# A change to a kernel

A Trainium2 kernel in raw Bass. Each change is traced through the code before it is run; then its result is given, and at the end why.

## The inputs

The reference program's inputs, by name, type and shape:

~~~text
x: float32 [64, 128, 512]
ctx_2048: float32 [64, 128, 512]
L0_attn_Wq: float32 [512, 512]
L0_attn_bq: float32 [512]
L0_attn_Wk: float32 [512, 512]
L0_attn_bk: float32 [512]
L0_attn_Wv: float32 [512, 512]
L0_attn_bv: float32 [512]
L0_attn_Wo: float32 [512, 512]
L0_attn_bo: float32 [512]
L0_xattn_Wi: float32 [1536, 16]
L0_xattn_bi: float32 [16]
L0_xattn_Wf: float32 [1536, 16]
L0_xattn_bf: float32 [16]
L0_xattn_ln_scale: float32 [512]
L0_ffn_select_weight: float32 [8, 512, 8]
L0_ffn_select_mean_diff: float32 [8, 512]
L0_ffn_imp_center: float32 [8]
L0_ffn_imp_slope: float32 [8]
L0_ffn_lora_update: float32 [8, 512, 8]
L0_ffn_lora_degen: float32 [8, 512, 8]
L0_ffn_bias_w: float32 [8, 512]
L0_ffn_debias_w: float32 [8, 512]
~~~

## The kernel

This version passes the check below. Parts that the changes do not touch are left out, as marked.

~~~python
from collections import namedtuple
from contextlib import ExitStack
import concourse.bass as bass
from concourse import mybir
ALU = mybir.AluOpType
ACT = mybir.ActivationFunctionType
AX_X = mybir.AxisListType.X
F32 = mybir.dt.float32
F32R = mybir.dt.float32r
BF16 = mybir.dt.bfloat16
P = 128
NT = 64
E = 512
CH = E // P
H = 16
D = E // H
HD = D + 1
G = 16
GW = 32 + H
NX = 8
NR = 8
NW = 2 * NX * NR + NX
NL = NX * NR + NX
# ... lines 24 to 30 stand in the diff
        self.k, self.regs, self.dma, self.u = k, regs, dma, u
    def older(self, n):
        return Tile(self.k - n, self.regs, self.dma, self.u)
    def parity(self):
        return self.k % 2
    def real(self):
        return self.regs is not None or 0 <= self.k < NT
    def index(self):
        return self.k if self.u is None else self.u * 2 + self.k
def upto(tile, back=0):
    if tile.regs is None:
        return min(max(tile.k + 1 - back, 0), NT)
    return tile.regs[tile.k + 1 - back]
def upto_quarter(tile, j):
    if tile.regs is None:
        return 4 * tile.k + j + 1
    return tile.regs[("quarter", 4 * tile.k + j + 1)]
def landed(tile, pieces):
    if tile.dma is None:
        return 16 * pieces * (tile.k // 2 + 1)
    return tile.dma[(pieces, tile.k // 2 + 1)]
def stored(tile):
    return 16 * tile.k if tile.dma is None else tile.dma[("out", tile.k)]
def bass_decoder(nc, x, ctx, wq, wk, wv, wo, bqkv, bo, rope, ident, mask_l, mask_r, head_rows,
                 w_gate, b_gate, ln_scale, w_expert, debias, degen, expert_rows, out):
    with ExitStack() as stack:
# ... lines 57 to 60 left out
        w_high = [sb(f"w{n}_high", [P, CH, E], F32R) for n in "qkvo"]
        w_low = [sb(f"w{n}_low", [P, CH, E], F32R) for n in "qkvo"]
        bias3 = sb("bias3", [P, 3 * E], BF16)
        bias_mid = sb("bias_mid", [1, 3 * E], BF16)
        ones_bf = sb("ones_bf", [P, P], BF16)
        ones_f = sb("ones_f", [P, P])
        bo_sb = sb("bo_sb", [P, E])
        id_sb = sb("id_sb", [P, P])
# ... lines 69 to 74 left out
        lns_sb = sb("lns_sb", [P, E])
        wx_sb = sb("wx_sb", [P, CH, NW])
        debias_sb = sb("debias_sb", [P, CH, NX])
        wx_prod = sb("wx_prod", [P, CH, NW])
        wx_shift = sb("wx_shift", [P, NW])
        degen_sb = sb("degen_sb", [NL, E])
        xrow_sb = sb("xrow_sb", [P, 3, NX])
        half_neg = sb("half_neg", [P, H])
        zeros = sb("zeros", [H, P])
        xb = [sb(f"xb{i}", [P, E]) for i in range(2)]
        xr = [sb(f"xr{i}", [P, E]) for i in range(2)]
        x_high = sb("x_high", [P, CH, P], F32R)
        x_low = sb("x_low", [P, CH, P], F32R)
        QT = sb("QT", [P, E])
        KT = sb("KT", [P, E])
        VT = sb("VT", [P, E])
        VG = sb("VG", [P, CH, P])
# ... lines 92 to 96 left out
        O_high = sb("O_high", [P, E], F32R)
        O_low = sb("O_low", [P, E], F32R)
        r1 = sb("r1", [P, E])
# ... lines 100 to 103 left out
        x1 = [sb(f"x1_{i}", [P, E]) for i in range(2)]
        cb = [sb(f"cb{i}", [P, E]) for i in range(2)]
# ... lines 106 to 120 left out
        Dx = [sb(f"Dx{i}", [P, 4, CH, P]) for i in range(2)]
# ... lines 122 to 127 left out
        sq = sb("sq", [P, H, D])
# ... lines 129 to 131 left out
        r2 = sb("r2", [P, E])
# ... lines 133 to 136 left out
        x2 = [sb(f"x2_{i}", [P, E]) for i in range(2)]
# ... lines 138 to 140 left out
        fz = sb("fz", [P, 2 * NX * NR])
        fz2 = sb("fz2", [P, NX, NR])
        f_sc = sb("f_sc", [P, NX])
        f_n1 = sb("f_n1", [P, NX])
        f_n2 = sb("f_n2", [P, NX])
        f_n3 = sb("f_n3", [P, NX])
        f_s = sb("f_s", [P, NX])
        f_u = sb("f_u", [P, NX])
        f_v = sb("f_v", [P, NX])
        f_e = sb("f_e", [P, NX])
        f_e1 = sb("f_e1", [P, NX])
        gate = sb("gate", [P, NX])
        g_max = sb("g_max", [P, 1])
        g_key = sb("g_key", [P, NX])
        g_kmax = sb("g_kmax", [P, 1])
        g_rest = [sb(f"g_rest{i}", [P, 1]) for i in range(2)]
        L = sb("L", [P, NL])
        LT = sb("LT", [NL, P])
        y3 = [sb(f"y3_{i}", [P, E]) for i in range(2)]
        st3 = sb("st3", [P, 6])
        mv3 = sb("mv3", [P, 2])
        ve3 = sb("ve3", [P, 1])
        rs3 = sb("rs3", [P, 1])
# ... lines 164 to 171 stand in the diff
            x1T_ps x1T_sb cT_ps cT_sb c1_ps c1_sb gate_ps gs_sb gabs_sb gexp_sb gln_sb logf_sb
            Fs_sb a_sb M_sb FM_sb aT_ps acol_sb QK_ps H_ps Hs_sb sq_sb
            hn0_sb hn1_sb hn2_sb hnn_sb hvar_sb hve_sb hrs_sb y1_sb y2_sb r2_sb
            st2_sb mv2_sb ve2_sb rs2_sb x2_sb rs2sq_sb
# ... lines 176 to 195 stand in the diff
            (xrow_sb[:], expert_rows.unsqueeze(0).broadcast_to([P, 3, NX])),
        ]
        CONST_IN = 16 * len(consts)
        def flat(t):
            return t[:].rearrange("p w v n -> p (w v n)")
        def chunks(t):
            return t[:].rearrange("p c n -> p (c n)")
        def edge(eng, t, *pairs):
            if t.regs is None:
                for semaphore, back in pairs:
                    eng.wait_ge(semaphore, upto(t, back))
        def steps(eng, step, stop=NT):
            for k in range(PEEL):
                step(Tile(k))
            with eng.Fori(PEEL // 2, stop // 2) as u:
                regs = {k: eng.snap(u * 2 + k) for k in range(-LAGS - 2, 3)}
                dma = {(n, k): eng.snap(u * (16 * n) + 16 * n * k) for n in (1, 4) for k in range(-1, 2)}
                dma |= {("out", k): eng.snap(u * 32 + 16 * k) for k in range(-LAGS, 2)}
                for k in range(2):
                    step(Tile(k, regs, dma, u))
            for k in range(stop, NT + LAGS):
                step(Tile(k))
        x_v = x.rearrange("b (u v w) e -> b w v u e", v=4, w=4)
# ... lines 219 to 226 stand in the diff
                    sp.dma_start(rows, x_v[t.index(), w]).then_inc(
                        s.x_in[t.parity()], 16)
            def load_res(t):
                sp.dma_start(xr[t.parity()][:], x[t.index()]).then_inc(s.r_in[t.parity()], 16)
            def load_ctx(t):
                sp.dma_start(cb[t.parity()][:], ctx[t.index()]).then_inc(s.c_in[t.parity()], 16)
            def store(t):
                sp.wait_ge(s.yo_sb, upto(t))
                sp.dma_start(out[t.index()], yo[:]).then_inc(s.y_out, 16)
            def spread_M(t):
                sp.wait_ge(s.M_sb, upto(t))
                edge(sp, t, (s.Dx_sb[3], 2))
                sp.dma_start(m_dram[t.parity()], M_row[:]).then_inc(s.m_out, 16)
                sp.wait_ge(s.m_out, stored(t.older(-1)))
# ... lines 241 to 251 stand in the diff
                if n2.real():
                    sp.wait_ge(s.xT_ps, upto(n2, 2))
                    load_x(n2)
                if n1.real():
                    sp.wait_ge(s.cT_ps, upto(n1, 2))
                    load_ctx(n1)
                    sp.wait_ge(s.r1_sb, upto(n1, 2))
                    load_res(n1)
                if f.real():
                    store(f)
                if c.real():
                    spread_M(c)
            steps(sp, step, NT - 2)
            sp.wait_ge(s.y_out, 16 * NT)
        @block.tensor
        def _(pe):
            mm = nc.tensor.matmul
            def transposes(dst, src):
                for c in range(CH):
                    last = nc.tensor.transpose(dst[:, c * P:(c + 1) * P], src[:, c * P:(c + 1) * P], id_sb[:])
                return last
            def bias(b, n):
                mm(bank[b][:], ones_bf[:], bias3[:, n * E:(n + 1) * E], start=True, stop=False)
            def product(b, high, low, n, first):
                for c in range(CH):
                    mm(bank[b][:], high[:, c, :], w_high[n][:, c, :], start=first and c == 0, stop=False)
                    mm(bank[b][:], high[:, c, :], w_low[n][:, c, :], start=False, stop=False)
                for c in range(CH):
                    last = mm(bank[b][:], low[:, c, :], w_high[n][:, c, :], start=False, stop=c == CH - 1)
                return last
            def p_xT(t):
                pe.wait_ge(s.x_in[t.parity()], landed(t, 4))
# ... lines 284 to 301 stand in the diff
            def p_VG(t):
                pe.wait_ge(s.VT_sb, upto(t))
                edge(pe, t, (s.QT_sb, 0), (s.fn1_sb, 4))
                transposes(bank[4], VT).then_inc(s.VG_ps, 1)
            def a_S(t):
                for j in range(4):
                    pe.wait_ge(s.C_sb[j], upto(t, 2))
                edge(pe, t, (s.QT_sb, 0), (s.KT_sb, 0), (s.Ohigh_sb, 1), (s.Olow_sb, 1))
                for w in range(4):
                    mm(quad[:, w, 0:P], pair_l[:], pair_r[:], start=True, stop=True, skip_group_check=True)
                for v in range(4):
                    for c in range(4):
                        cols = slice(v * P + 32 * c, v * P + 32 * c + 32)
                        for w in range(4):
                            rows = slice(32 * w, 32 * w + 32)
                            last = mm(quad[32 * c:32 * c + 32, w, 32 * v:32 * v + 32], QT[rows, cols], KT[rows, cols],
                                      start=False, stop=True, skip_group_check=True, tile_position=(32 * w, 32 * c))
                last.then_inc(s.S_ps, 1)
            def a_O(t):
                pe.wait_ge(s.pads_set, PADS)
                pe.wait_ge(s.PT_sb, upto(t))
                pe.wait_ge(s.VG_sb, upto(t))
                edge(pe, t, (s.sub_sb, 0), *[(s.C_sb[j], 2) for j in range(4)])
                for v in range(4):
                    for w in range(4):
                        for c in range(4):
                            rows = slice(32 * c, 32 * c + 32)
                            last = mm(quad[32 * w:32 * w + 32, c, 32 * v:32 * v + 32], VG[rows, v, 32 * w:32 * w + 32],
                                      PT[rows, w, v, :], start=True, stop=True, skip_group_check=True,
# ... lines 331 to 336 stand in the diff
                low = O_low[:].rearrange("p (c n) -> p c n", n=P)
                product(5, high, low, 3, True).then_inc(s.proj_ps, 1)
            def m_cT(t):
                pe.wait_ge(s.c_in[t.parity()], landed(t, 1))
                edge(pe, t, (s.xlow_sb, 0), (s.r1_sb, 1), (s.x1T_sb, 1))
                transposes(bank[5], cb[t.parity()]).then_inc(s.cT_ps, 1)
            def m_c1(t):
                edge(pe, t, (s.cT_sb, 0), (s.gs_sb, 0), (s.Hs_sb, 1))
                for c in range(CH):
                    last = mm(bank[7][:, c * P:(c + 1) * P], cT[t.parity()][:, c, :], center[:], start=True, stop=True)
                last.then_inc(s.c1_ps, 1)
            def m_x1T(t):
                pe.wait_ge(s.x1_sb, upto(t))
                edge(pe, t, (s.cT_sb, 0), (s.xlow_sb, -1), (s.r1_sb, 0))
                transposes(bank[5], x1[t.parity()]).then_inc(s.x1T_ps, 1)
            def m_gate(t):
                pe.wait_ge(s.x1T_sb, upto(t))
                edge(pe, t, (s.cT_sb, 0), (s.c1_sb, 1), (s.Hs_sb, 2))
                for n in range(CH):
                    mm(bank[7][0:GW, 0:P], wg_sb[:, 0, n, :], x1T[t.parity()][:, n, :], start=(n == 0), stop=False)
                for n in range(CH):
                    last = mm(bank[7][0:GW, 0:P], wg_ctx[:, n, :], cT[t.parity()][:, n, :], start=False,
                              stop=(n == CH - 1))
                last.then_inc(s.gate_ps, 1)
            def m_aT(t):
                pe.wait_ge(s.pads_set, PADS)
# ... lines 363 to 365 left out
                nc.tensor.transpose(bank[6][:, 0:H], a_row[:], id_sb[0:H, 0:H])
                nc.tensor.transpose(bank[6][:, H:2 * H], FM[:], id_sb[0:H, 0:H]).then_inc(s.aT_ps, 1)
            def m_QK(t):
                for j in range(3):
                    pe.wait_ge(s.Dm_sb[j], upto(t))
                edge(pe, t, (s.x1T_sb, 0), (s.cT_sb, 0), (s.sub_sb, -1), (s.Ohigh_sb, -1), (s.Olow_sb, -1))
                for n in range(CH):
                    for j in range(4):
                        rows = slice(32 * j, 32 * j + 32)
                        last = mm(quad[:, j, n * P:(n + 1) * P], cT[t.parity()][rows, n, :], x1T[t.parity()][rows, n, :],
                                  start=True, stop=True)
                last.then_inc(s.QK_ps, 1)
            def m_H(t):
                pe.wait_ge(s.LT_sb, upto(t, 3))
                for j in range(4):
                    pe.wait_ge(s.C_sb[j], upto(t))
                edge(pe, t, (s.c1_sb, 0), (s.acol_sb, 0), (s.y3_sb, 4), (s.x2T_sb, 2), (s.KT_sb, -2), (s.gs_sb, -1))
                for h in range(H):
                    last = mm(bank[6 + h // 8][:, (h % 8) * HD:(h % 8 + 1) * HD], Dx[t.parity()][:, h % 4, h // 4, :],
                              c1[:, h, :], start=True, stop=True)
                last.then_inc(s.H_ps, 1)
            def x_x2T(t):
                pe.wait_ge(s.x2_sb, upto(t))
                edge(pe, t, (s.Hs_sb, -1), (s.acol_sb, -2), (s.y3_sb, 2), (s.KT_sb, -3), (s.LT_sb, 2))
                transposes(bank[6], x2[t.parity()]).then_inc(s.x2T_ps, 1)
            def x_F(t):
                pe.wait_ge(s.x2T_sb, upto(t))
                pe.wait_ge(s.QT_sb, upto(t, -4))
                edge(pe, t, (s.VT_sb, -3), (s.VG_sb, -3))
                for c in range(CH):
                    last = mm(bank[4][:, 0:NW], x2T[:, c, :], wx_sb[:, c, :], start=(c == 0), stop=(c == CH - 1))
                last.then_inc(s.F_ps, 1)
            def x_LT(t):
                pe.wait_ge(s.L_sb, upto(t))
                pe.wait_ge(s.KT_sb, upto(t, -5))
                edge(pe, t, (s.Hs_sb, -2), (s.acol_sb, -3), (s.y3_sb, 1), (s.x2T_sb, -1))
                nc.tensor.transpose(bank[6][0:NL, 0:P], L[:], id_sb[:]).then_inc(s.LT_ps, 1)
            def x_Y(t):
# ... lines 404 to 420 stand in the diff
                    a_S(b)
                if d.real():
                    m_H(d)
                if b.real():
                    p_v(b)
                    m_cT(b)
                if c.real():
                    m_aT(c)
                    m_c1(c)
                if b.real():
                    p_VG(b)
                if g.real():
                    x_Y(g)
                if a.real():
                    p_xT(a)
# ... lines 436 to 455 left out
        def _(act):
            go = nc.scalar.activation
            def p_xT(t):
                act.wait_ge(s.xT_ps, upto(t))
                edge(act, t, (s.q_ps, 1), (s.k_ps, 1), (s.v_ps, 1))
                go(chunks(x_high), bank[5][:], ACT.Copy).then_inc(s.xhigh_sb, 1)
            def p_VG(t):
                act.wait_ge(s.VG_ps, upto(t))
                edge(act, t, (s.O_ps, 1))
                go(chunks(VG), bank[4][:], ACT.Copy).then_inc(s.VG_sb, 1)
            def a_exp(t):
                act.wait_ge(s.sub_sb, upto(t))
                edge(act, t, (s.sum_sb, 1), (s.PT_sb, 1))
                go(flat(ex), flat(ex), ACT.Exp).then_inc(s.ex_sb, 1)
            def a_O(t):
                act.wait_ge(s.O_ps, upto(t))
                edge(act, t, (s.proj_ps, 1))
                go(O_high[:].rearrange("p (g c n) -> p c g n", c=4, n=2),
                   quad[:, :, 0:P].rearrange("p c (g n) -> p c g n", n=2), ACT.Copy).then_inc(s.Ohigh_sb, 1)
            def m_cT(t):
                act.wait_ge(s.cT_ps, upto(t))
                edge(act, t, (s.c1_ps, 2), (s.gate_ps, 2), (s.QK_ps, 2))
                go(chunks(cT[t.parity()]), bank[5][:], ACT.Copy).then_inc(s.cT_sb, 1)
            def m_c1(t):
                act.wait_ge(s.c1_ps, upto(t))
                edge(act, t, (s.H_ps, 1))
                go(c1[:, :, 0:D], bank[7][:].rearrange("p (h d) -> p h d", d=D), ACT.Copy).then_inc(s.c1_sb, 1)
            def m_x1T(t):
                act.wait_ge(s.x1T_ps, upto(t))
                edge(act, t, (s.gate_ps, 2), (s.QK_ps, 2))
                go(chunks(x1T[t.parity()]), bank[5][:], ACT.Copy).then_inc(s.x1T_sb, 1)
            def m_gs(t):
                act.wait_ge(s.gate_ps, upto(t))
                edge(act, t, (s.gabs_sb, 1), (s.logf_sb, 1), (s.a_sb, 1))
                go(gs[:], bank[7][0:GW, 0:P], ACT.Identity, bias=bg_sb[:]).then_inc(s.gs_sb, 1)
            def m_softplus(t):
                act.wait_ge(s.gabs_sb, upto(t))
                go(g_exp[32:GW, :], g_abs[32:GW, :], ACT.Exp).then_inc(s.gexp_sb, 1)
                act.wait_ge(s.gexp_sb, upto(t))
                edge(act, t, (s.logf_sb, 1))
                go(g_ln[32:GW, :], g_exp[32:GW, :], ACT.Ln, bias=1.0).then_inc(s.gln_sb, 1)
            def m_acol(t):
                act.wait_ge(s.aT_ps, upto(t))
                edge(act, t, (s.hn0_sb, 2))
                go(a_col[t.parity()][:], bank[6][:, 0:H], ACT.Copy)
                go(eFM[t.parity()][:], bank[6][:, H:2 * H], ACT.Exp, scale=-1.0).then_inc(s.acol_sb, 1)
            def m_Dx(t, j):
# ... lines 503 to 506 left out
                for n in range(CH):
                    h = 4 * n + j
                    last = go(Dx[t.parity()][:, j, n, :], Mb[t.parity()][:, h, :], ACT.Exp,
                              bias=a_col[t.parity()][:, h:h + 1], scale=-1.0)
                last.then_inc(s.Dx_sb[j], 1)
            def m_Hs(t):
                act.wait_ge(s.H_ps, upto(t))
                edge(act, t, (s.hn1_sb, 1), (s.y1_sb, 1))
                for m in range(2):
                    last = go(Hs[:, 8 * m:8 * m + 8, :], bank[6 + m][:, 0:8 * HD].rearrange("p (h d) -> p h d", d=HD),
                              ACT.Copy)
                last.then_inc(s.Hs_sb, 1)
            def r_sq(t):
                act.wait_ge(s.Hs_sb, upto(t))
                edge(act, t, (s.hvar_sb, 1))
                go(sq[:], Hs[:, :, 0:D], ACT.Square).then_inc(s.sq_sb, 1)
            def x_x2T(t):
                act.wait_ge(s.x2T_ps, upto(t))
                edge(act, t, (s.F_ps, 1))
                go(chunks(x2T), bank[6][:], ACT.Copy).then_inc(s.x2T_sb, 1)
            def x_exp(t):
                act.wait_ge(s.fv_sb, upto(t))
                edge(act, t, (s.fe1_sb, 1))
                go(f_e[:], f_v[:], ACT.Exp, scale=-1.0).then_inc(s.fe_sb, 1)
            def x_LT(t):
                act.wait_ge(s.LT_ps, upto(t))
# ... lines 533 to 549 stand in the diff
                    x_exp(f)
                if b.real():
                    m_cT(b)
                if c.real():
# ... lines 554 to 560 stand in the diff
                if c.real():
                    m_c1(c)
                    m_Dx(c, 2)
                    m_Dx(c, 0)
                    m_Dx(c, 1)
                if e.real():
                    x_x2T(e)
                if c.real():
                    m_Dx(c, 3)
                if b.real():
                    m_x1T(b)
                    m_gs(b)
                    m_softplus(b)
                if f.real():
                    x_LT(f)
# ... lines 576 to 581 left out
        def _(pool):
            tt = nc.gpsimd.tensor_tensor
            def p_xres(t):
                pool.wait_ge(s.r_in[t.parity()], landed(t, 1))
                pool.wait_ge(s.r1_sb, upto(t, 2))
                tt(xr[t.parity()][:], xr[t.parity()][:], bo_sb[:], ALU.add).then_inc(s.xres_sb, 1)
            def a_scale(t):
                pool.wait_ge(s.rec_sb, upto(t))
                tt(ex[:], ex[:], w_rec[:].unsqueeze(3).broadcast_to([P, 4, 4, 32]), ALU.mult).then_inc(s.exn_sb, 1)
            def m_mask(t, j):
                pool.wait_ge(s.pads_set, PADS)
                pool.wait_ge(s.Dx_sb[j], upto(t))
                nc.gpsimd.affine_select(Dx[t.parity()][:, j], Dx[t.parity()][:, j], compare_op=ALU.is_ge, fill=0.0, base=0,
                                        pattern=[[0, CH], [1, P]],
                                        channel_multiplier=-1).then_inc(s.Dm_sb[j], 1)
            def r_pow(t):
                pool.wait_ge(s.hve_sb, upto(t))
                edge(pool, t, (s.y1_sb, 1))
                tt(h_rs[:], h_ve[:], half_neg[:], ALU.pow).then_inc(s.hrs_sb, 1)
            def r_y2(t):
                pool.wait_ge(s.y1_sb, upto(t))
                tt(r2[:], r2[:], lns_sb[:], ALU.mult).then_inc(s.y2_sb, 1)
            def r_r2(t):
                pool.wait_ge(s.y2_sb, upto(t))
                edge(pool, t, (s.x1_sb, 0))
                tt(r2[:], r2[:], x1[t.parity()][:], ALU.add).then_inc(s.r2_sb, 1)
            def rsqrt(t, ve, rs, ve_sem, rs_sem, used):
# ... lines 609 to 623 stand in the diff
                    p_xres(a)
                if c.real():
                    m_mask(c, 0)
                    m_mask(c, 1)
                if d.real():
                    r_r2(d)
                if b.real():
                    rsqrt(b, ve1, rs1, s.ve1_sb, s.rs1_sb, s.x1_sb)
                if c.real():
                    m_mask(c, 3)
                if a.real():
                    a_scale(a)
                if d.real():
                    rsqrt(d, ve2, rs2, s.ve2_sb, s.rs2_sb, s.x2_sb)
                if c.real():
# ... lines 639 to 647 left out
        def _(dve):
            tt = nc.vector.tensor_tensor
            ts = nc.vector.tensor_scalar
            stt = nc.vector.scalar_tensor_tensor
            red = nc.vector.tensor_reduce
            def turn(dst, b):
                return nc.vector.transpose(dst[:].rearrange("p (g h n) -> p h g n", h=H, n=2), bank[b][:])
            def p_QT(t):
                dve.wait_ge(s.q_ps, upto(t))
                edge(dve, t, (s.S_ps, 1))
                turn(QT, 4).then_inc(s.QT_sb, 1)
# ... lines 659 to 666 left out
            def p_low(t):
                dve.wait_ge(s.xhigh_sb, upto(t))
                edge(dve, t, (s.q_ps, 1), (s.k_ps, 1), (s.v_ps, 1))
                tt(chunks(x_low), bank[5][:], chunks(x_high), ALU.subtract).then_inc(s.xlow_sb, 1)
# ... lines 671 to 674 left out
            def a_sub(t):
                dve.wait_ge(s.max_sb, upto(t))
                edge(dve, t, (s.PT_sb, 1))
                tt(ex[:], scores, neg_max[:].unsqueeze(3).broadcast_to([P, 4, 4, 32]), ALU.add).then_inc(s.sub_sb, 1)
# ... lines 679 to 689 left out
            def a_low(t):
                dve.wait_ge(s.Ohigh_sb, upto(t))
                edge(dve, t, (s.proj_ps, 1))
                tt(O_low[:].rearrange("p (g c n) -> p c g n", c=4, n=2),
                   quad[:, :, 0:P].rearrange("p c (g n) -> p c g n", n=2),
                   O_high[:].rearrange("p (g c n) -> p c g n", c=4, n=2), ALU.subtract).then_inc(s.Olow_sb, 1)
            def norm_stats(t, r, st, mv, ve, st_sem, mv_sem, ve_sem):
                edge(dve, t, (ve_sem, 1))
                nc.vector.bn_stats(st[:], r[:]).then_inc(st_sem, 1)
                dve.wait_ge(s.pads_set, PADS)
# ... lines 700 to 702 left out
                ts(ve[:], mv[:, 1:2], LN_EPS, None, ALU.add).then_inc(ve_sem, 1)
            def a_r1(t):
                dve.wait_ge(s.proj_ps, upto(t))
                dve.wait_ge(s.xres_sb, upto(t))
                tt(r1[:], bank[5][:], xr[t.parity()][:], ALU.add).then_inc(s.r1_sb, 1)
# ... lines 708 to 711 left out
            def a_x1(t):
                dve.wait_ge(s.rs1_sb, upto(t))
                edge(dve, t, (s.r2_sb, 2), (s.x1T_ps, 2))
                ts(x1[t.parity()][:], r1[:], mv1[:, 0:1], rs1[:], ALU.subtract, ALU.mult).then_inc(s.x1_sb, 1)
            def m_abs(t):
                dve.wait_ge(s.gs_sb, upto(t))
                edge(dve, t, (s.gexp_sb, 1))
                stt(out=g_abs[32:GW, :], in0=gs[32:GW, :], scalar=-1.0, in1=gs[32:GW, :], op0=ALU.mult,
                    op1=ALU.min).then_inc(s.gabs_sb, 1)
            def m_scan(t):
                dve.wait_ge(s.gln_sb, upto(t))
                stt(out=log_f[:], in0=gs[32:GW, :], scalar=0.0, in1=g_ln[32:GW, :], op0=ALU.min,
                    op1=ALU.subtract).then_inc(s.logf_sb, 1)
# ... lines 725 to 729 left out
                tt(a_row[:], gs[0:H, :], Fs[:], ALU.subtract).then_inc(s.a_sb, 1)
                dve.wait_ge(s.a_sb, upto(t))
                if t.regs is not None or t.k >= 1:
# ... lines 733 to 736 left out
                tt(FM[:], Fs[:], M_row[:], ALU.add).then_inc(s.FM_sb, 1)
            def m_C(t, j):
                dve.wait_ge(s.QK_ps, upto(t))
                dve.wait_ge(s.Dm_sb[j], upto(t))
                stt(out=Dx[t.parity()][:, j], in0=quad[:, j, :].rearrange("p (c n) -> p c n", n=P),
                    scalar=float(D) ** -0.5, in1=Dx[t.parity()][:, j], op0=ALU.mult, op1=ALU.mult).then_inc(s.C_sb[j], 1)
            def r_norm(t):
                dve.wait_ge(s.Hs_sb, upto(t))
                dve.wait_ge(s.acol_sb, upto(t))
                stt(out=h_n0[:], in0=Hs[:, :, D], scalar=-1.0, in1=eFM[t.parity()][:], op0=ALU.mult,
                    op1=ALU.max).then_inc(s.hn0_sb, 1)
                dve.wait_ge(s.hn0_sb, upto(t))
                tt(h_n1[:], Hs[:, :, D], h_n0[:], ALU.max).then_inc(s.hn1_sb, 1)
                dve.wait_ge(s.hn1_sb, upto(t))
                ts(h_n2[:], h_n1[:], ML_EPS, 1e18, ALU.add, ALU.min).then_inc(s.hn2_sb, 1)
                dve.wait_ge(s.hn2_sb, upto(t))
                stt(out=h_nn[:], in0=h_n2[:], scalar=ML_EPS, in1=h_n2[:], op0=ALU.mult, op1=ALU.mult).then_inc(s.hnn_sb, 1)
            def r_var(t):
# ... lines 755 to 759 left out
                stt(out=h_ve[:], in0=h_var[:], scalar=1.0 / D, in1=h_nn[:], op0=ALU.mult, op1=ALU.add).then_inc(s.hve_sb, 1)
            def r_y(t):
                dve.wait_ge(s.hrs_sb, upto(t))
                dve.wait_ge(s.x2_sb, upto(t, 1))
                tt(r2[:].rearrange("p (h d) -> p h d", d=D), Hs[:, :, 0:D],
                   h_rs[:].unsqueeze(2).broadcast_to([P, H, D]), ALU.mult).then_inc(s.y1_sb, 1)
# ... lines 766 to 769 left out
            def r_x2(t):
                dve.wait_ge(s.rs2_sb, upto(t))
                tt(rs2sq[:], rs2[:], rs2[:], ALU.mult).then_inc(s.rs2sq_sb, 1)
                dve.wait_ge(s.y3_sb, upto(t, 2))
                edge(dve, t, (s.x2T_ps, 2))
                ts(x2[t.parity()][:], r2[:], mv2[:, 0:1], rs2[:], ALU.subtract, ALU.mult)
                dve.wait_ge(s.rs2sq_sb, upto(t))
                ts(x2sq[t.parity()][:], mv2[:, 1:2], rs2sq[:], float(E), ALU.mult, ALU.mult).then_inc(s.x2_sb, 1)
            nw = NX * NR
            def x_shift(t):
                dve.wait_ge(s.F_ps, upto(t))
                edge(dve, t, (s.L_sb, 1), (s.fn2_sb, 1))
                tt(fz[:], bank[4][:, 0:2 * nw], wx_shift[:, 0:2 * nw], ALU.subtract).then_inc(s.fz_sb, 1)
                stt(out=f_n1[:], in0=bank[4][:, 2 * nw:NW], scalar=-2.0, in1=wx_shift[:, 2 * nw:NW],
                    op0=ALU.mult, op1=ALU.add).then_inc(s.fn1_sb, 1)
            def x_choose(t):
                dve.wait_ge(s.fz_sb, upto(t))
                tt(fz2[:], fz[:, 0:nw].rearrange("p (n r) -> p n r", r=NR),
                   fz[:, 0:nw].rearrange("p (n r) -> p n r", r=NR), ALU.mult).then_inc(s.fz2_sb, 1)
                dve.wait_ge(s.fn1_sb, upto(t))
                dve.wait_ge(s.x2_sb, upto(t))
                ts(f_n2[:], f_n1[:], x2sq[t.parity()][:], None, ALU.add).then_inc(s.fn2_sb, 1)
# ... lines 792 to 796 left out
                tt(f_s[:], f_sc[:], f_n3[:], ALU.mult).then_inc(s.fs_sb, 1)
                dve.wait_ge(s.fs_sb, upto(t))
                tt(f_u[:], f_s[:], xrow_sb[:, 0, :], ALU.subtract).then_inc(s.fu_sb, 1)
                dve.wait_ge(s.fu_sb, upto(t))
                edge(dve, t, (s.fe_sb, 1))
                tt(f_v[:], f_u[:], xrow_sb[:, 1, :], ALU.mult).then_inc(s.fv_sb, 1)
            def x_gate(t):
                dve.wait_ge(s.fe_sb, upto(t))
                ts(f_e1[:], f_e[:], 1.0, None, ALU.add).then_inc(s.fe1_sb, 1)
# ... lines 806 to 810 left out
                stt(out=g_key[:], in0=gate[:], scalar=g_max[:], in1=xrow_sb[:, 2, :], op0=ALU.is_equal,
                    op1=ALU.mult).then_inc(s.gkey_sb, 1)
                edge(dve, t, (s.y3_sb, 2))
                ts(g_rest[t.parity()][:], g_max[:], -1.0, 2.0, ALU.mult, ALU.add)
# ... lines 815 to 818 left out
                ts(L[:, nw:NL], g_key[:], g_kmax[:], g_max[:], ALU.is_equal, ALU.mult).then_inc(s.oh_sb, 1)
                dve.wait_ge(s.oh_sb, upto(t))
                tt(L[:, 0:nw].rearrange("p (n r) -> p n r", r=NR),
                   fz[:, nw:2 * nw].rearrange("p (n r) -> p n r", r=NR),
                   L[:, nw:NL].unsqueeze(2).broadcast_to([P, NX, NR]), ALU.mult).then_inc(s.L_sb, 1)
            def x_y3(t):
                dve.wait_ge(s.Y_ps, upto(t))
                dve.wait_ge(s.x2_sb, upto(t))
                edge(dve, t, (s.yo_sb, 2))
                stt(out=y3[t.parity()][:], in0=x2[t.parity()][:], scalar=g_rest[t.parity()][:], in1=bank[6][:],
                    op0=ALU.mult, op1=ALU.add).then_inc(s.y3_sb, 1)
            def x_stats(t):
                dve.wait_ge(s.y3_sb, upto(t))
                edge(dve, t, (s.rs3_sb, 1))
                norm_stats(t, y3[t.parity()], st3, mv3, ve3, s.st3_sb, s.mv3_sb, s.ve3_sb)
            def x_yo(t):
                dve.wait_ge(s.rs3_sb, upto(t))
                dve.wait_ge(s.y_out, stored(t))
                ts(yo[:], y3[t.parity()][:], mv3[:, 0:1], rs3[:], ALU.subtract, ALU.mult).then_inc(s.yo_sb, 1)
# ... lines 838 to 844 stand in the diff
            dve.wait_ge(s.center_set, 3)
            for n in range(2):
                row = slice(32 * n, 32 * n + 1)
                nc.vector.memset(pair_l[row, :].rearrange("p (g n) -> p g n", n=2)[:, :, n], 1.0).then_inc(s.center_set, 1)
                last = nc.vector.memset(pair_r[row, :].rearrange("p (g n) -> p g n", n=2)[:, :, 1 - n], -1e30)
# ... lines 850 to 864 stand in the diff
                tt(bias_rest[n], bias_in[n], bias3[0:1, cols], ALU.subtract).then_inc(s.bias_step, 1)
                dve.wait_ge(s.bias_step, 5 * n + 2)
                nc.vector.tensor_copy(bias_mid[:, cols], bias_rest[n]).then_inc(s.bias_step, 1)
# ... lines 868 to 894 stand in the diff
                if f.real():
                    x_choose(f)
                if b.real():
                    a_sum(b)
                    a_rec(b)
                if d.real():
                    r_norm(d)
                if b.real():
                    p_VT(b)
                    a_PT(b)
                if d.real():
# ... lines 906 to 912 stand in the diff
                if g.real():
                    x_stats(g)
                if b.real():
                    a_low(b)
                if d.real():
                    r_y(d)
                if f.real():
                    x_gate(f)
                if a.real():
                    p_QT(a)
                if b.real():
                    a_r1(b)
                    a_stats(b)
                    a_x1(b)
                if a.real():
                    p_KT(a)
                if c.real():
                    for j in (1, 3, 0, 2):
                        m_C(c, j)
                if g.real():
                    x_yo(g)
                if e.real():
                    x_shift(e)
                if b.real():
                    m_abs(b)
                if d.real():
# ... lines 939 to 944 stand in the diff
    import numpy as np
    import concourse.bacc as bacc
    from concourse.bass_utils import run_bass_kernel_spmd as run
    i = {n: np.ascontiguousarray(a) for n, a in inputs.items()}
    pair = np.arange(E).reshape(H, D // 2, 2).transpose(0, 2, 1).reshape(E)
    token = np.arange(P) % 32 * 4 + np.arange(P) // 32
    inv = (1.0 / 10000.0 ** (np.arange(0, D, 2, dtype=np.float32) / np.float32(D))).astype(np.float32)
    freq = (token.astype(np.float32)[:, None] * inv).astype(np.float32).astype(np.float64)
    cos, sin = np.cos(freq), np.sin(freq)
    cos2, sin2 = np.concatenate([cos, cos], 1), np.concatenate([-sin, sin], 1)
    scale = D ** -0.5
    rope = np.stack([cos2 * scale, sin2 * scale, cos2, sin2], 1).astype(np.float32)
    row_i, col_i = np.arange(P) % 8, np.arange(4 * P) % 8
    mask_l, mask_r = np.zeros((P, P)), np.zeros((P, 4 * P))
# ... lines 959 to 965 left out
    def flat(a):
        return a.transpose(1, 0, 2).reshape(E, NX * NR)
# ... lines 968 to 971 left out
    arrays = {
# ... lines 973 to 975 left out
        "bqkv": np.concatenate([i["L0_attn_bq"][pair], i["L0_attn_bk"][pair], i["L0_attn_bv"]])[None],
        "bo": i["L0_attn_bo"][None],
        "rope": rope, "ident": np.eye(P, dtype=np.float32),
# ... lines 979 to 985 left out
        "degen": np.concatenate([i["L0_ffn_lora_degen"].transpose(0, 2, 1).reshape(NX * NR, E),
                                 i["L0_ffn_bias_w"]]),
        "expert_rows": np.stack([i["L0_ffn_imp_center"], i["L0_ffn_imp_slope"],
                                 np.arange(NX, 0, -1, dtype=np.float32)]),
# ... lines 990 to 996 left out
    out = nc.dram_tensor("out_dram", (NT, P, E), F32, kind="ExternalOutput").ap()
    bass_decoder(nc, out=out, **args)
    return run(nc, [ins], core_ids=[0]).results[0]["out_dram"]
~~~

## The check

Each version is built for the chip and then run in the instruction-level simulator with its race detector on. The run must end, and the outputs must be finite and agree with the reference within bounds. A version can fail by a data race, a semaphore race, a deadlock, NaN or inf, wrong values, a read of memory that it has not written, or a refusal by the build. The simulator fills memory that was never written with NaN and refuses most reads of bytes that still belong to an earlier tile.

## Change 1, to the kernel above

~~~diff
--- before.py
+++ after.py
@@ -24,7 +24,7 @@
 LN_EPS = 1e-5
 ML_EPS = 1e-6
 LAGS = 6
-PADS = 7
+PADS = 6
 PEEL = 10
 class Tile:
     def __init__(self, k, regs=None, dma=None, u=None):
@@ -164,8 +164,8 @@
         yo = sb("yo", [P, E])
         quad = stack.enter_context(nc.psum_tensor("quad", [P, 4, 512], F32))
         bank = {i: stack.enter_context(nc.psum_tensor(f"bank{i}", [P, 512], F32)) for i in range(4, 8)}
-        once = """const_in w_in bias_step prod_set shift_ps scale_set
-            shift_set pads_set high_set low_set center_set""".split()
+        once = """const_in first_in bias_step prod_set shift_ps scale_set ones_set
+            shift_set pads_set high_set low_set low_o_set center_set""".split()
         each = """xT_ps xhigh_sb xlow_sb q_ps k_ps v_ps QT_sb KT_sb VT_sb VG_ps VG_sb xres_sb
             S_ps max_sb sub_sb ex_sb sum_sb rec_sb exn_sb PT_sb
             O_ps Ohigh_sb Olow_sb proj_ps r1_sb st1_sb mv1_sb ve1_sb rs1_sb x1_sb
@@ -176,20 +176,22 @@
             x2T_ps x2T_sb F_ps fz_sb fz2_sb fn1_sb fn2_sb fn3_sb fs_sb fu_sb fv_sb fe_sb fe1_sb
             gate_sb gmax_sb gkey_sb gkmax_sb oh_sb L_sb LT_ps LT_sb Y_ps y3_sb st3_sb mv3_sb
             ve3_sb rs3_sb yo_sb""".split()
-        four = "Dx_sb Dm_sb C_sb".split()
+        four = "Dx_sb Dm_sb C_sb w_in".split()
         two = "x_in c_in r_in mb_in".split()
         semaphores = {n: sem(n) for n in once + each + ["y_out", "m_out"]}
         semaphores |= {n: [sem(f"{n}{j}") for j in range(4)] for n in four}
         semaphores |= {n: [sem(f"{n}{j}") for j in range(2)] for n in two}
         s = namedtuple("Semaphores", semaphores)(**semaphores)
-        w_in = [[Dx[0][:, i].rearrange("p c n -> p (c n)") for i in range(CH)],
+        staged = [[Dx[0][:, i].rearrange("p c n -> p (c n)") for i in range(CH)],
                 [Dx[1][:, i].rearrange("p c n -> p (c n)") for i in range(CH)],
                 [Mb[0][:, 4 * c:4 * c + 4, :].rearrange("p g n -> p (g n)") for c in range(CH)],
                 [Mb[1][:, 4 * c:4 * c + 4, :].rearrange("p g n -> p (g n)") for c in range(CH)]]
         bias_in = [t[0:1, :] for t in (y3[0], y3[1], yo)]
         bias_rest = [t[0:1, :] for t in (x1[0], x1[1], x2[0])]
+        first = [(id_sb[:], ident), *[(bias_in[n], bqkv[:, n * E:(n + 1) * E]) for n in range(3)]]
+        FIRST_IN = 16 * len(first)
         consts = [
-            *[(bias_in[n], bqkv[:, n * E:(n + 1) * E]) for n in range(3)], (bo_sb[:], bo.broadcast_to([P, E])), (id_sb[:], ident),
+            (bo_sb[:], bo.broadcast_to([P, E])),
             (wg_sb[:], w_gate.rearrange("(m c p) n -> p m c n", p=P, c=CH)), (bg_sb[:], b_gate),
             (lns_sb[:], ln_scale.broadcast_to([P, E])), (wx_sb[:], w_expert.rearrange("(c p) n -> p c n", p=P)),
             (debias_sb[:], debias.rearrange("(c p) n -> p c n", p=P)), (degen_sb[:], degen),
@@ -219,8 +221,6 @@
         block = stack.enter_context(nc.Block())
         @block.sync
         def _(sp):
-            for dst, src in consts:
-                sp.dma_start(dst, src).then_inc(s.const_in, 16)
             def load_x(t):
                 for w in range(4):
                     rows = xb[t.parity()][32 * w:32 * w + 32, :]
@@ -241,11 +241,15 @@
                 sp.dma_start(Mb[t.parity()][:], m_dram[t.parity()].unsqueeze(0).broadcast_to([P, H, P])).then_inc(
                     s.mb_in[t.parity()], 16)
             load_x(Tile(0))
-            load_res(Tile(0))
-            load_ctx(Tile(0))
+            for dst, src in first:
+                sp.dma_start(dst, src).then_inc(s.first_in, 16)
             for n, w in enumerate((wq, wk, wv, wo)):
                 for c in range(CH):
-                    sp.dma_start(w_in[n][c], w[c * P:(c + 1) * P]).then_inc(s.w_in, 16)
+                    sp.dma_start(staged[n][c], w[c * P:(c + 1) * P]).then_inc(s.w_in[n], 16)
+            load_ctx(Tile(0))
+            for dst, src in consts:
+                sp.dma_start(dst, src).then_inc(s.const_in, 16)
+            load_res(Tile(0))
             load_x(Tile(1))
             def step(a):
                 n2, n1, c, f = a.older(-2), a.older(-1), a.older(1), a.older(6)
@@ -284,18 +288,28 @@
                 edge(pe, t, (s.cT_sb, 1), (s.r1_sb, 2), (s.x1T_sb, 2))
                 transposes(bank[5], xb[t.parity()]).then_inc(s.xT_ps, 1)
             def p_q(t):
-                if t.k == 0 and t.regs is None:
-                    pe.wait_ge(s.low_set, 4)
+                if t.regs is None:
+                    pe.wait_ge(s.low_set, 1)
+                    pe.wait_ge(s.bias_step, 5)
+                    pe.wait_ge(s.ones_set, 1)
                 pe.wait_ge(s.xlow_sb, upto(t))
                 edge(pe, t, (s.xhigh_sb, 0), (s.VT_sb, 1), (s.VG_sb, 1), (s.fn1_sb, 5))
                 bias(4, 0)
                 product(4, x_high, x_low, 0, False).then_inc(s.q_ps, 1)
             def p_k(t):
+                if t.regs is None:
+                    pe.wait_ge(s.low_set, 2)
+                    pe.wait_ge(s.bias_step, 10)
                 pe.wait_ge(s.x2T_sb, upto(t, 4))
                 edge(pe, t, (s.xhigh_sb, 0), (s.xlow_sb, 0), (s.Hs_sb, 3), (s.acol_sb, 2), (s.y3_sb, 6), (s.LT_sb, 6))
                 bias(6, 1)
                 product(6, x_high, x_low, 1, False).then_inc(s.k_ps, 1)
             def p_v(t):
+                if t.regs is None:
+                    pe.wait_ge(s.low_set, 3)
+                    pe.wait_ge(s.bias_step, 15)
+                    if t.k > 0:
+                        pe.wait_ge(s.shift_set, 1)
                 edge(pe, t, (s.xhigh_sb, 0), (s.xlow_sb, 0), (s.VG_sb, 1), (s.QT_sb, 0), (s.fn1_sb, 4))
                 bias(4, 2)
                 product(4, x_high, x_low, 2, False).then_inc(s.v_ps, 1)
@@ -331,6 +345,8 @@
                                       tile_position=(32 * c, 32 * w))
                 last.then_inc(s.O_ps, 1)
             def a_proj(t):
+                if t.regs is None:
+                    pe.wait_ge(s.low_o_set, 1)
                 pe.wait_ge(s.Olow_sb, upto(t))
                 edge(pe, t, (s.Ohigh_sb, 0), (s.cT_sb, 0), (s.xlow_sb, -1), (s.x1T_sb, 1))
                 high = O_high[:].rearrange("p (c n) -> p c n", n=P)
@@ -404,17 +420,22 @@
                 pe.wait_ge(s.acol_sb, upto(t, -4))
                 edge(pe, t, (s.LT_sb, 0), (s.Hs_sb, -3), (s.x2T_sb, -1), (s.KT_sb, -5))
                 mm(bank[6][:], LT[:], degen_sb[:], start=True, stop=True).then_inc(s.Y_ps, 1)
-            pe.wait_ge(s.const_in, CONST_IN)
-            pe.wait_ge(s.prod_set, 3)
-            pe.wait_ge(s.pads_set, PADS)
-            for c in range(CH):
-                last = mm(bank[4][:, 0:NW], ones_f[:], wx_prod[:, c, :], start=(c == 0), stop=(c == CH - 1))
-            last.then_inc(s.shift_ps, 1)
-            pe.wait_ge(s.shift_set, 1)
-            pe.wait_ge(s.bias_step, 15)
-            pe.wait_ge(s.center_set, 11)
+            pe.wait_ge(s.first_in, FIRST_IN)
+            def shift():
+                pe.wait_ge(s.prod_set, 3)
+                pe.wait_ge(s.QT_sb, 2)
+                pe.wait_ge(s.VG_sb, 1)
+                for c in range(CH):
+                    last = mm(bank[4][:, 0:NW], ones_f[:], wx_prod[:, c, :], start=(c == 0), stop=(c == CH - 1))
+                last.then_inc(s.shift_ps, 1)
             def step(a):
                 b, c, d, e, f, g = [a.older(n) for n in range(1, 7)]
+                if a.regs is None and a.k == 1:
+                    pe.wait_ge(s.const_in, CONST_IN)
+                    pe.wait_ge(s.pads_set, PADS)
+                    pe.wait_ge(s.center_set, 11)
+                if a.regs is None and a.k == 2:
+                    shift()
                 if c.real():
                     m_gate(c)
                 if b.real():
@@ -533,17 +554,21 @@
                 edge(act, t, (s.Y_ps, 1))
                 go(LT[:], bank[6][0:NL, 0:P], ACT.Copy).then_inc(s.LT_sb, 1)
             nc.scalar.preload_act_table_set("natural_log_exp_and_others")
-            act.wait_ge(s.const_in, CONST_IN)
-            act.wait_ge(s.w_in, 16 * 4 * CH)
-            act.wait_ge(s.scale_set, 1)
+            act.wait_ge(s.scale_set, 2)
             for n in range(4):
+                act.wait_ge(s.w_in[n], 16 * CH)
                 for c in range(CH):
-                    last = go(w_high[n][:, c, :], w_in[n][c], ACT.Copy)
+                    last = go(w_high[n][:, c, :], staged[n][c], ACT.Copy)
                 last.then_inc(s.high_set, 1)
-            act.wait_ge(s.low_set, 4)
-            act.wait_ge(s.pads_set, PADS)
+                if n == 0:
+                    p_xT(Tile(0))
             def step(a):
                 b, c, d, e, f = [a.older(n) for n in range(1, 6)]
+                if a.regs is None and a.k == 1:
+                    act.wait_ge(s.const_in, CONST_IN)
+                    act.wait_ge(s.pads_set, PADS)
+                    act.wait_ge(s.low_set, 3)
+                    act.wait_ge(s.low_o_set, 1)
                 if d.real():
                     r_sq(d)
                 if f.real():
@@ -554,7 +579,7 @@
                     m_acol(c)
                 if b.real():
                     p_VG(b)
-                if a.real():
+                if a.real() and not (a.regs is None and a.k == 0):
                     p_xT(a)
                 if b.real():
                     a_O(b)
@@ -609,15 +634,16 @@
                 pool.wait_ge(ve_sem, upto(t))
                 edge(pool, t, (used, 1))
                 tt(rs[:], ve[:], half_neg[:, 0:1], ALU.pow).then_inc(rs_sem, 1)
-            pool.wait_ge(s.const_in, CONST_IN)
             nc.gpsimd.memset(half_neg[:], -0.5).then_inc(s.pads_set, 1)
             nc.gpsimd.memset(c1[:], 1.0).then_inc(s.pads_set, 1)
+            pool.wait_ge(s.const_in, CONST_IN)
             tt(wg_ctx[:], wg_sb[:, 1], wg_sb[:, 2], ALU.add).then_inc(s.pads_set, 1)
             pool.wait_ge(s.pads_set, PADS)
             pool.wait_ge(s.high_set, 4)
+            pool.wait_ge(s.w_in[3], 16 * CH)
             for c in range(CH):
-                last = tt(w_low[3][:, c, :], w_in[3][c], w_high[3][:, c, :], ALU.subtract)
-            last.then_inc(s.low_set, 1)
+                last = tt(w_low[3][:, c, :], staged[3][c], w_high[3][:, c, :], ALU.subtract)
+            last.then_inc(s.low_o_set, 1)
             def step(a):
                 b, c, d, e, f = [a.older(n) for n in range(1, 6)]
                 if a.real():
@@ -838,7 +864,7 @@
             nc.vector.memset(bias3[:], 0.0)
             nc.vector.memset(zeros[:], 0.0).then_inc(s.pads_set, 1)
             nc.vector.memset(ones_f[:], 1.0).then_inc(s.pads_set, 1)
-            nc.vector.memset(ones_bf[:], 1.0).then_inc(s.pads_set, 1)
+            nc.vector.memset(ones_bf[:], 1.0).then_inc(s.ones_set, 1)
             nc.vector.memset(pair_l[:], 0.0).then_inc(s.center_set, 1)
             nc.vector.memset(pair_r[:], 0.0).then_inc(s.center_set, 1)
             nc.vector.memset(center[:], 0.0).then_inc(s.center_set, 1)
@@ -850,15 +876,12 @@
                 last.then_inc(s.center_set, 1)
             for i in range(4):
                 nc.vector.memset(center[32 * i:32 * i + 32, 32 * i:32 * i + 32], -1.0 / D).then_inc(s.center_set, 1)
-            dve.wait_ge(s.const_in, CONST_IN)
+            dve.wait_ge(s.first_in, FIRST_IN)
             dve.wait_ge(s.center_set, 11)
             tt(center[:], center[:], id_sb[:], ALU.add).then_inc(s.pads_set, 1)
-            dve.wait_ge(s.w_in, 16 * 4 * CH)
-            for c in range(CH):
-                ts(w_in[0][c], w_in[0][c], float(D) ** -0.5, None, ALU.mult)
             ts(bias_in[0], bias_in[0], float(D) ** -0.5, None, ALU.mult).then_inc(s.scale_set, 1)
             dve.wait_ge(s.scale_set, 1)
-            for n in range(3):
+            def split_bias(n):
                 cols = slice(n * E, (n + 1) * E)
                 nc.vector.tensor_copy(bias3[0:1, cols], bias_in[n]).then_inc(s.bias_step, 1)
                 dve.wait_ge(s.bias_step, 5 * n + 1)
@@ -868,27 +891,46 @@
                 nc.vector.tensor_copy(bias3[32:33, cols], bias_rest[n]).then_inc(s.bias_step, 1)
                 dve.wait_ge(s.bias_step, 5 * n + 3)
                 tt(bias3[64:65, cols], bias_rest[n], bias_mid[:, cols], ALU.subtract).then_inc(s.bias_step, 1)
+            def split_weight(n):
+                dve.wait_ge(s.high_set, n + 1)
+                dve.wait_ge(s.w_in[n], 16 * CH)
+                for c in range(CH):
+                    last = tt(w_low[n][:, c, :], staged[n][c], w_high[n][:, c, :], ALU.subtract)
+                last.then_inc(s.low_set, 1)
+            dve.wait_ge(s.w_in[0], 16 * CH)
             for c in range(CH):
-                middle = wx_sb[:, c, 2 * nw:NW]
-                tt(wx_prod[:, c, 0:nw].rearrange("p (n r) -> p n r", r=NR),
-                   wx_sb[:, c, 0:nw].rearrange("p (n r) -> p n r", r=NR),
-                   middle.unsqueeze(2).broadcast_to([P, NX, NR]), ALU.mult)
-                last = tt(wx_prod[:, c, nw:2 * nw].rearrange("p (n r) -> p n r", r=NR),
-                          wx_sb[:, c, nw:2 * nw].rearrange("p (n r) -> p n r", r=NR),
-                          debias_sb[:, c, :].unsqueeze(2).broadcast_to([P, NX, NR]), ALU.mult)
-            last.then_inc(s.prod_set, 1)
-            tt(wx_prod[:, :, 2 * nw:NW], wx_sb[:, :, 2 * nw:NW], wx_sb[:, :, 2 * nw:NW],
-               ALU.mult).then_inc(s.prod_set, 2)
-            dve.wait_ge(s.shift_ps, 1)
-            nc.vector.tensor_copy(wx_shift[:], bank[4][:, 0:NW]).then_inc(s.shift_set, 1)
-            dve.wait_ge(s.shift_set, 1)
-            for n in range(3):
-                dve.wait_ge(s.high_set, n + 1)
+                last = ts(staged[0][c], staged[0][c], float(D) ** -0.5, None, ALU.mult)
+            last.then_inc(s.scale_set, 1)
+            split_bias(0)
+            split_weight(0)
+            p_low(Tile(0))
+            split_bias(1)
+            split_weight(1)
+            split_bias(2)
+            split_weight(2)
+            def products():
+                dve.wait_ge(s.const_in, CONST_IN)
+                dve.wait_ge(s.pads_set, PADS)
                 for c in range(CH):
-                    last = tt(w_low[n][:, c, :], w_in[n][c], w_high[n][:, c, :], ALU.subtract)
-                last.then_inc(s.low_set, 1)
+                    middle = wx_sb[:, c, 2 * nw:NW]
+                    tt(wx_prod[:, c, 0:nw].rearrange("p (n r) -> p n r", r=NR),
+                       wx_sb[:, c, 0:nw].rearrange("p (n r) -> p n r", r=NR),
+                       middle.unsqueeze(2).broadcast_to([P, NX, NR]), ALU.mult)
+                    last = tt(wx_prod[:, c, nw:2 * nw].rearrange("p (n r) -> p n r", r=NR),
+                              wx_sb[:, c, nw:2 * nw].rearrange("p (n r) -> p n r", r=NR),
+                              debias_sb[:, c, :].unsqueeze(2).broadcast_to([P, NX, NR]), ALU.mult)
+                last.then_inc(s.prod_set, 1)
+                tt(wx_prod[:, :, 2 * nw:NW], wx_sb[:, :, 2 * nw:NW], wx_sb[:, :, 2 * nw:NW],
+                   ALU.mult).then_inc(s.prod_set, 2)
+            def keep_shift():
+                dve.wait_ge(s.shift_ps, 1)
+                nc.vector.tensor_copy(wx_shift[:], bank[4][:, 0:NW]).then_inc(s.shift_set, 1)
             def step(a):
                 b, c, d, e, f, g = [a.older(n) for n in range(1, 7)]
+                if a.regs is None and a.k == 2:
+                    keep_shift()
+                if a.regs is None and a.k == 4:
+                    dve.wait_ge(s.shift_set, 1)
                 if b.real():
                     a_max(b)
                     a_sub(b)
@@ -906,7 +948,7 @@
                     r_var(d)
                 if g.real():
                     x_y3(g)
-                if a.real():
+                if a.real() and not (a.regs is None and a.k == 0):
                     p_low(a)
                 if e.real():
                     r_x2(e)
@@ -939,6 +981,8 @@
                     r_stats(d)
                 if b.real():
                     m_scan(b)
+                if a.regs is None and a.k == 1:
+                    products()
             steps(dve, step)
 def kernel(**inputs):
     import ml_dtypes
~~~

### Trace

1. Hunks in order.
 - `PADS` goes from 7 to 6.
 - Semaphores: `first_in`, `ones_set` and `low_o_set` are added, and `w_in` becomes four.
 - The staging list is renamed `staged`. `ident` and the three bias rows move into `first`.
 - SP: the load order becomes x0, `first`, weights, ctx0, `consts`, res0, x1.
 - PE: `p_q`, `p_k`, `p_v` and `a_proj` gain waits. The shift matmul on bank 4 becomes `shift()`, called at the head of step 2, and const waits move to step 1.
 - ACT: per-weight waits, `p_xT(Tile(0))` in the prologue, other waits at step 1.
 - Pool: memsets before `const_in`, and w_o's low part signals `low_o_set`.
 - DVE: `ones_set`, `split_bias`, `split_weight`, an early `p_low(Tile(0))`, `products()` at the end of step 1, `keep_shift()` at the head of step 2, and a `shift_set` wait at step 4.

2. Does `PADS` match its increments? Pool gives three: half_neg, c1, wg_ctx. DVE gives zeros, ones_f and the center add. That is 6, since ones_bf now goes to `ones_set`, on which PE's `p_q` waits for 1. Closed.

3. Who loads `id_sb` before its readers? DVE's center add waits `first_in` at `FIRST_IN` = 64 (four DMAs), and PE waits the same before any step. The biases share that full count, so no partial sum is accepted. Each `w_in[n]` gets 4 DMAs, and `16 * CH` = 64 is its full total. Closed.

4. Could ACT round w_q before it is scaled? `ts(bias_in[0]...)` brings `scale_set` to 1. The last of the four `ts(staged[0][c]...)` brings it to 2, and ACT waits `s.scale_set, 2`. `split_weight(0)` waits `high_set` 1, which ACT raises only after that. Closed by the value 2.

5. Do the PE waits cover the split operands? `split_bias(n)` starts at 5n and adds 5, the printed internal waits being 5n+1, 5n+2 and 5n+3. `p_q`, `p_k` and `p_v` wait 5, 10 and 15, with `low_set` at 1, 2 and 3. `low_set` is now raised by DVE alone and ends at 3. `a_proj` waits `low_o_set` 1 from Pool. These waits hold.

6. Does the prologue of ACT and DVE move for tile 0? PE's step 0 issues `p_xT(0)`, after `first_in` and x_in. ACT rounds w_q, signals `high_set` 1, then runs `p_xT(0)`, giving `xhigh_sb` 1. DVE finishes `split_weight(0)`, then `p_low` waits `xhigh_sb` 1. No later weight is needed for that, and SP issues everything here without waiting. The step-loop calls for tile 0 are skipped by `not (a.regs is None and a.k == 0)`, so counts stay at one per tile. Closed.

7. Could staging memory be overwritten early? `Dx[0]` and `Dx[1]` are first written by ACT's `m_Dx`, after its step 1 waits `low_set` 3 and `low_o_set` 1. `Mb[0]` is filled only after `M_sb` 1, which DVE raises after its splits. `Mb[1]` follows `M_sb` 2, far behind ACT's `low_o_set` wait. Closed.

8. Is bank 4 free at `shift()`? Before it, the bank holds tile 1's q result, read by `p_QT(1)`, and `pe.wait_ge(s.QT_sb, 2)` covers that read. The VG result of tile 0 is covered by `VG_sb` 1. `p_v(1)` comes later in step 2 and waits `shift_set` 1. Memory reuse is ordered.

9. Can `shift()` ever get its `prod_set` 3? Its only increments are in `products()`: 1 from the last chunk and 2 from the final product. DVE calls it when `a.k == 1`, and the printed tail of DVE's step is `m_abs(b)`, `r_stats(d)`, `m_scan(b)`, then `products()`. At a.k = 1, b is Tile(0), which is real, so `m_abs` and `m_scan` run first.

10. What does `m_abs(Tile(0))` need? `dve.wait_ge(s.gs_sb, upto(t))`, here 1. `gs_sb` is raised by ACT's `m_gs(b)`, also in ACT's step 1, after `act.wait_ge(s.gate_ps, upto(t))`, again 1. `gate_ps` is raised only by the last matmul in PE's `m_gate`.

11. When does PE issue `m_gate(Tile(0))`? PE's step has `if c.real(): m_gate(c)` with c = `a.older(2)`. For a.k = 0 and 1, c.k is -2 and -1, which are not real. For a.k = 2, c.k = 0. The added lines stand in front of it:
 `if a.regs is None and a.k == 2:` / `shift()` / `if c.real():` / `m_gate(c)`.
 So PE stops at `pe.wait_ge(s.prod_set, 3)` before the gate matmul of tile 0 has been issued.

12. The chain with values: PE in step 2 holds at `prod_set` 0 of 3. DVE in step 1 holds in `m_abs(0)` at `gs_sb` 0 of 1. ACT in step 1 holds in `m_gs(0)` at `gate_ps` 0 of 1. The producer of `gate_ps` 1 lies behind PE's wait. The cycle is PE, DVE, ACT, PE.

13. Could anything break the cycle? The PE instruction stream passes a wait only when it is met. The Trainium skill on TensorE gives a reorder of weight loads ahead of running matmuls, with matmuls kept in program order, so `m_gate` does not pass. The `prod_set` wait does not rely on timing. In the old version the products were computed in DVE's prologue, before any step, so no such dependency existed. PE lines 436 to 455 are left out, but the sequence of `m_gate` after `shift()` is printed, and a second gate call there would unbalance `gate_ps`.

14. Does `keep_shift()` matter? It is at the head of DVE's step 2, and DVE never leaves step 1. It neither helps nor adds a separate failure.

15. Weighing: counts, staging, scaling and bank 4 close on named waits. The wait in step 11 is met on every schedule, at the third PE step, before any output is stored. The forecast is a hang, with PE, DVE and ACT waiting on one another over `prod_set`, `gs_sb` and `gate_ps`.

Verdict before the run: it deadlocks (chance of passing: 4 in 100).

### Result

The version deadlocked.

~~~text
DeadlockException: Deadlock detected!
simulate(): machine quiescent with 6 timeline(s) still parked — deadlock:
  Core 0: DVE waits for ACT, ACT waits for PE, PE waits for DVE.
  The program has branches, so an instruction said to be still to come may never run.
  Core 0: DVE is stuck at I-6186 (EventSemaphore, just before kernel.py:745): gs_sb (Sem150) is 0 and must be >= 1. ACT I-4756 (Activation, kernel.py:511) would add 1, but comes 2 instructions after I-4754, where ACT is stuck; 11 more instructions would add to it.
  Core 0: ACT is stuck at I-4754 (EventSemaphore, just before kernel.py:511): gate_ps (Sem149) is 0 and must be >= 1. PE I-703 (Matmult, kernel.py:374) would add 1, but comes 14 instructions after I-687, where PE is stuck; 11 more instructions would add to it.
  Core 0: PE is stuck at I-687 (EventSemaphore, just before kernel.py:429): prod_set (Sem103) is 0 and must be >= 3. DVE I-6208 (TensorTensor, kernel.py:919) would add 1, but comes 16 instructions after I-6186, where DVE is stuck; 1 more instruction would add to it.
  Core 0: PL is stuck at I-5647 (TensorTensor, kernel.py:615): rec_sb (Sem130) is 1 and must be >= 2. DVE I-6221 (Reciprocal, kernel.py:711) would add 1, but comes 24 instructions after I-6186, where DVE is stuck; 10 more instructions would add to it.
  Core 0: SP is stuck at I-109 (EventSemaphore, just before kernel.py:239): M_sb (Sem157) is 0 and must be >= 1. DVE I-6196 (TensorScalarPtr, kernel.py:760) would add 1, but comes 6 instructions after I-6186, where DVE is stuck; 11 more instructions would add to it.
~~~

## Trying a fix

Step 12 of the trace found this cycle: `gs_sb` 0 of 1, `gate_ps` 0 of 1, `prod_set` 0 of 3. The call of `shift()` before `m_gate(c)` sets it off. Tile 0's gate must issue first; `shift()` can follow, still ahead of `p_v(1)`, without reordering DVE.

~~~diff
--- before.py
+++ after.py
@@ -435,8 +435,8 @@
                     pe.wait_ge(s.pads_set, PADS)
                     pe.wait_ge(s.center_set, 11)
+                if c.real():
+                    m_gate(c)
                 if a.regs is None and a.k == 2:
                     shift()
-                if c.real():
-                    m_gate(c)
                 if b.real():
                     a_S(b)
~~~

`m_gate(0)` uses bank 7 and raises `gate_ps`, so ACT can run `m_gs(0)` and `m_softplus(0)`, DVE can finish its step 1 and `products()` can give `prod_set` 3. Bank 4 stays guarded by `QT_sb` 2, `VG_sb` 1 and the `shift_set` wait in `p_v(1)`. `keep_shift()` then gets `shift_ps`. What remains is a fault that the hang hid, such as a left-out reader of a constant that now lacks its `const_in` wait; that risk is small. Chance of passing: 88 in 100.

The patched version passed the check.

The run confirms that with `m_gate(c)` issued first nothing waits forever, and that no hidden fault shows in the simulator; the patched version was not run on a chip. The patch cures the fault and keeps all moves of the change. PE still holds `a_S(1)` until DVE's `products()` is done, as the change had it. Calling `products()` before `m_abs(b)` in the same DVE step would also break the ring; no run tested it.

## Why change 1 failed

The code gives the deciding rule: a wait blocks all later instructions of its own engine, so a producer must not depend on work queued behind the wait that it is to release. Before the change DVE computed the products in its prologue, ahead of every step. The TensorE page lets only weight loads move ahead and keeps matmuls in program order, so a chip would likely hang too; not run.

The trace in hindsight. The forecast was right. Steps 9 to 12 decided it, and they hold: the increments of `prod_set`, the tile indices at `a.k` 1 and 2, and the three held waits. Step 9 calls `m_abs(b)`, `r_stats(d)`, `m_scan(b)` the printed tail, and the join between the kernel listing and the diff leaves out no line there. Step 13 rested in part on left-out PE lines, and the message settles it: the `gate_ps` matmul comes 14 instructions after the stuck wait. The passing run of the patched version, which leaves the lines of steps 2 to 7 alone and moves `shift()` within the same PE step, also supports steps 2 to 8 in the simulator.

To carry over. When one-time setup is moved from a prologue into numbered steps of several engines, list for each new wait what its producer's engine must finish first, and check that none of it stands behind that wait on the waiting engine.
